# A change to a kernel

A Trainium2 kernel in raw Bass. Each change is traced through the code before it is run; then its result is given, and at the end why.

## The inputs

From the reference program:

~~~python
kernel_name = 'mk_flamingo_gated_d1_seqx_r4_ee61b5'
~~~

The reference program's inputs, by name, type and shape:

~~~text
x: float32 [4, 512, 256]
ctx_1024: float32 [4, 512, 256]
g_xattn: float32 [1]
g_ffn: float32 [1]
L0_xattn_W_proj: float32 [256, 256]
L0_xattn_b_proj: float32 [256]
L0_ffn_Wg: float32 [8, 256]
L0_ffn_W1: float32 [8, 512, 256]
L0_ffn_W2: float32 [8, 512, 256]
L0_ffn_W3: float32 [8, 256, 512]
~~~

## The kernel

This version passes the check below. Parts that the changes do not touch are left out, as marked.

~~~python
from contextlib import ExitStack
import numpy as np
import concourse.bass as bass
from concourse import mybir
F32 = mybir.dt.float32
BF16 = mybir.dt.bfloat16
F16 = mybir.dt.float16
U32 = mybir.dt.uint32
I32 = mybir.dt.int32
ALU = mybir.AluOpType
ACT = mybir.ActivationFunctionType
AX = mybir.AxisListType
P = 128
B, T, D = 4, 512, 256
H, HD, WINDOW = 16, 16, 64
E, FI, TOPK = 8, 512, 2
NTOK = B * T
TPB = T // P
NT = NTOK // P
DB, FB = D // P, FI // P
EPS = 1e-5
Q_SCALE = 1.0 / HD ** 0.5
QUAD = 32
BAND = QUAD + 2 * WINDOW
PARTS = 6 * HD
ROWS = PARTS + 3
GROUP = 4
NG = H // GROUP
SLOTS_OF = (((0, 1, 2), (3, 5), (4,)), ((2, 3, 4), (1, 5), (0,)))
NEG = -1e30
REGION = NTOK + P
NTILES = NTOK * TOPK // P + E - 1
SPARE = E - 1
DROWS = SPARE + 1
ROW = D + 2
CHUNK = DB * FI
NCHUNKS = 3 * E
X_SCALE = 2.0 ** 11
SPLIT_ORDER = [chunk for i in range(E) for chunk in ((0, i), (1 + i // (E // 2), i % (E // 2)))]
SPLIT_ORDER += [(w, e) for w in (1, 2) for e in range(E // 2, E)]
STAGED = [i for i, (w, _) in enumerate(SPLIT_ORDER) if w]
PLACES = 6
def stage_of(i):
    n = STAGED.index(i)
    return n % PLACES, n // PLACES + 1, STAGED[n - PLACES] if n >= PLACES else None
C_ID, C_MS, C_MT = 0, P, P + 3 * BAND
C_UP = C_MT + 2 * P
C_ONE = C_UP + P
NCB = C_ONE + P
F_ID, F_ONE = 0, P
C_IOTA, C_REG = 2 * P, 2 * P + E
C_TILE = C_REG + E
C_DEST = C_TILE + NTILES
C_HALF = C_DEST + NT
C_P = C_HALF + NTILES
NCF = C_P + 1
SHEADS = [(0, 3), (3, 3), (6, 2)]
NS = DB * len(SHEADS)
def max_unit(i):
    half, i = divmod(i, NS * TPB // 2)
    k, n = SHEADS[i % len(SHEADS)]
    return i // len(SHEADS), range(DB * k + half, DB * (k + n) + half - 1, DB)
P_BUFS = 3
def constants():
# ... lines 65 to 67 left out
    for kind in range(3):
# ... lines 69 to 95 left out
    pad[:, :, D] = (NTOK + spare[:, None] * P + p[None, :]).astype(np.int32).view(np.float32)
    return c, np.ascontiguousarray(cb), pad
SCAN_UNIT = ((8, 9, 10, 11, 12, 13, 14, 15), (2, 4, 12, 13, 14, 15), (2, 4, 6, 7, 9, 10, 11, 12, 13, 14))
SCANS = [(b, v) for b, units in enumerate(SCAN_UNIT) for v in units]
PREPARE = ({1: ["kpart1", "ln1"], 2: ["xn"], 3: ["ksplit", "qturn"], 6: ["qpart1"], 7: ["qsplit"], 8: ["xbias"], 9: ["even"]},
           {6: ["ln1"], 7: ["xn"], 8: ["kpart1", "qturn"], 9: ["ksplit", "qpart1"], 10: ["qsplit"], 11: ["even"],
            12: ["xbias"]})
def heads_of(g):
    first = DB * GROUP * (g % 2) + g // 2
    return range(first, first + DB * GROUP - 1, DB)
def prepare(b, names):
    made = {"even": ("stack", b, 0), "kpart1": ("part1", b, 0), "ksplit": ("split", b, 0), "qpart1": ("part1", b, 1), "qsplit": ("split", b, 1)}
    return [made.get(name, (name, b)) for name in names]
def schedule():
    steps = [("ln1", 0), ("xn", 0), ("qturn", 0), ("part1", 0, 0), ("split", 0, 0), ("part1", 0, 1), ("split", 0, 1),
             ("stack", 0, 0), ("part1", 1, 0), ("split", 1, 0), ("vcopy", 0)]
    smax = [("smax", 0, u) for u in range(NS * TPB)]
    steps += smax[0:10] + [("ln1", 1)] + smax[10:]
    steps += [("mrow", 0), ("mturn", 0), ("xn", 1), ("qturn", 1), ("part1", 1, 1), ("split", 1, 1), ("stack", 1, 0),
              ("stack", 1, 1), ("bias",)]
    second = {4: [("vcopy", 1), ("xbias", 0)], 6: [("xbias", 1)]}
    splits = 0
    for b in range(B):
        first, last = (5, 13) if b == 0 else (0, 12)
        taken = 0
        for v in range(4 * NG):
            due = taken
            if b + 1 < B and first <= v:
                due = min(NS * TPB, -(-NS * TPB * (v + 1 - first) // (last - first)))
            banks = [("smax", b + 1, u) for u in range(taken, due)]
            taken = due
            steps.append(("score", b, v, 0))
            if b == B - 1 and splits:
                steps.append(("wlow", splits - 1))
            steps += banks[0:1]
# ... lines 131 to 151 left out
            if b < B - 1:
                steps += [("wscan", i) for i in range(NCHUNKS) if SCANS[i] == (b, v)]
                again = [i for i in range(NCHUNKS) if SCANS[i] == (b, v) or b == 1 and v == 0 and SCANS[i][0] == 0]
                steps += [("wload", i + E) for i in again if i + E < NCHUNKS and (b or not again)]
                if b == B - 2:
                    steps += {15: [("wpower",)]}.get(v, [])
            else:
                steps += {0: [("wturn",)], 1: [("wcast",)]}.get(v, [])
                if v >= 2:
                    steps.append(("whigh", splits))
                    splits += 1
            if b == B - 2 and v == 8:
                steps.append(("wstage",))
            if b + 2 < B:
                steps += prepare(b + 2, PREPARE[b].get(v, []))
            if b == 0:
                steps += second.get(v, [])
    steps.append(("pv", B - 1, 4 * NG - 1))
    steps.append(("yout", B - 1, NG - 1))
    b = B - 1
    highs, lows = iter(range(splits, NCHUNKS)), iter(range(splits - 1, NCHUNKS))
    last = ["high", "low", ("yturn", b, NG - 1), ("ynorm", b, NG - 1), ("pturn", b, 0), ("pturn", b, 1), "high", "high", "high",
            "low", ("proj", b, 0), ("proj", b, 1), ("ln2", b, 0), ("ln2", b, 1), ("xn2", b, 0), ("gturn", b, 0), ("xn2", b, 1),
            "high", ("gate", b, 0), ("gturn", b, 1), ("gate", b, 1), ("top2", b, 0), ("gates", b, 0), ("rank", b, 0),
            ("send", b, 0), "high", "high", ("scores2", b), ("top2", b, 1), ("gates", b, 1), ("rank", b, 1), ("send", b, 1),
            ("table",)]
    for step in last:
        steps.append(("whigh", next(highs)) if step == "high" else ("wlow", next(lows)) if step == "low" else step)
    steps += [("whigh", i) for i in highs] + [("wlow", i) for i in lows]
    return steps
def by_scalar(step):
    return step[1] < B - 2 or step[1] == B - 1 and step[:3] != ("pturn", B - 1, 0)
def routed(b, part):
    if b == B - 1:
        return TPB // 2 * part, TPB // 2 * (part + 1), b + part
    return 0, TPB, b
def post(b, v):
    steps = [[], [("yturn", b, NG - 1), ("ynorm", b, NG - 1)], [("pturn", b, 0), ("pturn", b, 1)],
             [("proj", b, 0), ("proj", b, 1)], [("ln2", b, 0)], [("xn2", b, 0)], [("gturn", b, 0), ("gturn", b, 1)],
             [("gate", b, 0), ("gate", b, 1)], [("top2", b, 0)], [("rank", b, 0), ("gates", b, 0), ("send", b, 0)]]
    if b == B - 2:
        at = {1: [("yturn", b, NG - 1), ("ynorm", b, NG - 1)], 2: [("pturn", b, 0)], 3: [("proj", b, 0), ("pturn", b, 1)],
              4: [("proj", b, 1)], 5: [("ln2", b, 0)], 6: [("xn2", b, 0)], 8: [("gturn", b, 0)], 9: [("gate", b, 0), ("gturn", b, 1)],
              10: [("gate", b, 1)], 11: [("top2", b, 0)], 13: [("rank", b, 0), ("gates", b, 0), ("send", b, 0)]}
        steps = [at.get(v, []) for v in range(4 * NG)]
    return steps[v] if v < len(steps) else []
def build(nc, x, ctx_in, ctx_t, g_xattn, g_ffn, wp, bp, wg, w1, w2, w3, cst, cstb, pad, ones, out, xs):
    steps = schedule()
    pm_use, freed = {}, {}
    counts = {"pm_free": 0, "ts_ready": 0}
    for step in steps:
        if step[0] in ("wturn", "wcast", "mturn", "yturn", "pturn", "proj", "gturn", "gate", "rank"):
            pm_use[step] = len(pm_use) + 1
            by = "ts_ready" if step[0] in ("pturn", "gturn") and by_scalar(step) else "pm_free"
            counts[by] += 1
            freed[step] = counts[by]
    with ExitStack() as stack:
        def sb(name, shape, dt=F32):
            return stack.enter_context(nc.sbuf_tensor(name, shape, dt))
        def bank(name, n=1):
            return stack.enter_context(nc.psum_tensor(name, [P, 512 * n], F32))
        def sem(name):
            return stack.enter_context(nc.semaphore(name))
        CF, CB = sb("CF", [P, NCF]), sb("CB", [P, NCB], BF16)
        X = sb("X", [P, NT, D])
        C = sb("C", [P, 2, TPB, D])
        VA = sb("VA", [P, 2, TPB, H, 2 * HD])
        XN = sb("XN", [P, TPB, DB, HD, H // DB])
        PART = sb("PART", [P, 2, 3, DB, T], BF16)
        RES = sb("RES", [P, DB, T])
        QS = sb("QS", [P, 2, H, T], BF16)
        KS = sb("KS", [P, 2, H, T], BF16)
        PR = sb("PR", [P, P_BUFS, GROUP, 2 * P])
        W1S = sb("W1S", [P, 1 + E, CHUNK])
        CT = W1S[:, 0, :].rearrange("p (b t) -> p b t", b=DB)
        WRAW = W1S[:, 1:1 + E, :]
        WP, WG, BT = sb("WP", [P, DB, D]), sb("WG", [P, DB, E]), sb("BT", [P, D])
        YS = sb("YS", [P, T])
        YN = sb("YN", [P, TPB, D])
        YR = sb("YR", [P, TPB, GROUP])
        TS = sb("TS", [P, 2, DB, P])
        XR = sb("XR", [P, TPB, TOPK, ROW])
        XRH = [XR[:, :, k, 0:D].bitcast(F16) for k in range(TOPK)]
        XRB = XR[:, :, :, 0:D].bitcast(F16)
# ... lines 236 to 238 left out
        VE, RS, HALF = sb("VE", [P, 2, TPB]), sb("RS", [P, B, TPB]), sb("HALF", [P, TPB])
        VE2, RS2 = sb("VE2", [P, TPB]), sb("RS2", [P, TPB])
        GT = sb("GT", [P, 2])
        TG = sb("TG", [P, 2])
        MX, MR = sb("MX", [P, 2, TPB, H]), sb("MR", [P, TPB, H])
        MS = sb("MS", [P, TPB, 3, H], BF16)
        MT = sb("MT", [3 * H, 2, T], BF16)
        SC = sb("SC", [P, TPB, E])
        M8, I8 = sb("M8", [P, TPB, 8]), sb("I8", [P, TPB, 8], U32)
        IDF = sb("IDF", [P, TPB, TOPK])
        OH = sb("OH", [P, TOPK, TPB, E])
        PICK = sb("PICK", [P, TPB, E])
        AB, AC = sb("AB", [P, TPB, E], BF16), sb("AC", [P, TPB + 1, E], BF16)
        DF = sb("DF", [P, TPB])
        EX = sb("EX", [P, TPB])
        G2 = sb("G2", [P, TPB, TOPK])
        SLOT, HIT = sb("SLOT", [P, TPB, E]), sb("HIT", [P, TPB, E])
        POSF, POS = sb("POSF", [P, TPB, TOPK]), sb("POS", [P, TPB, TOPK], U32)
        MXW, MW = sb("MXW", [P, 3, E]), sb("MW", [P, 3])
        WE = sb("WE", [P, 3], I32)
        EM, DG = sb("EM", [3, 1]), sb("DG", [3, 3])
        WE2 = sb("WE2", [P, 3])
        UP = sb("UP", [P, 3], I32)
        DOWN = sb("DOWN", [P, 3])
        PPOS = sb("PPOS", [1, E], I32)
        CNT, TIL, END = sb("CNT", [P, E]), sb("TIL", [P, E], I32), sb("END", [P, E])
        TILF, ONE8 = sb("TILF", [P, E]), sb("ONE8", [P, E])
        late = VA[0:1, 0, :, :, :].rearrange("p t h c -> p (t h c)")
        PAST, BEF = (late[:, NTILES * E * i:NTILES * E * (i + 1)].rearrange("p (j e) -> p j e", e=E) for i in range(2))
        TE, TB, TR = sb("TE", [1, NTILES]), sb("TB", [1, NTILES]), sb("TR", [1, NTILES])
        TX, TN = sb("TX", [1, 3, NTILES], I32), sb("TN", [1, NTILES], I32)
        XG = sb("XG", [P, NTILES, 2])
        WF = [W1S[:, :, :].rearrange("p e i -> p (e i)").bitcast(F16),
              KS[:, :, :, :].rearrange("p a h t -> p (a h t)").bitcast(F16),
              QS[:, :, :, :].rearrange("p a h t -> p (a h t)").bitcast(F16)]
        arena = VA[:, :, :, :, :].rearrange("p a t h c -> p (a t h c)")
        parts = PART[:, :, :, :, :].rearrange("p s n b t -> p (s n b t)").bitcast(F32)
        STAGE = [XN[:, :, :, :, :].rearrange("p t b c h -> p (t b c h)")] + [
            parts[:, CHUNK * i:CHUNK * (i + 1)] for i in range(3)] + [
            C[:, i, :, :].rearrange("p t d -> p (t d)") for i in range(2)]
        SIL = arena[:, 0:2 * FI].rearrange("p (n i) -> p n i", n=2)
        HS = arena[:, 2 * FI:4 * FI].rearrange("p (n i) -> p n i", n=2)
        HH = arena[:, 4 * FI:8 * FI].bitcast(F16).rearrange("p (n s i) -> p n s i", n=4, s=2)
        arena2 = PR[:, :, :, :].rearrange("p a h t -> p (a h t)")
        XT = arena2[:, 0:4 * D].bitcast(F16).rearrange("p (n s b t) -> p n s b t", n=4, s=2, b=DB)
        YO = arena2[:, 4 * D:8 * D].rearrange("p (n d) -> p n d", n=4)
        YX, GS = YN[:, 0:2, :], YN[:, 2, 0:NTILES]
        HT = [half.bitcast(F16).rearrange("p (n s b t) -> p n s b t", n=2, s=2, b=FB)[:, i]
              for half in (W1S[:, E, :], arena2[:, 8 * D:12 * D]) for i in range(2)]
        PT = [bank("PT0"), bank("PT1")]
        PS = [bank("PS0"), bank("PS1")]
        PK = [bank("PK0"), bank("PK1")]
        PY = bank("PY")
        PM = bank("PM")
        tail = {("pturn", B - 1, 0): PT[0], ("pturn", B - 1, 1): PT[1], ("proj", B - 1, 0): PS[0],
                ("proj", B - 1, 1): PS[1], ("gturn", B - 1, 0): PK[0], ("gturn", B - 1, 1): PK[1],
                ("gate", B - 1, 0): PM, ("gate", B - 1, 1): PY,
                ("rank", B - 1, 0): PT[0], ("rank", B - 1, 1): PT[1]}
        for half in range(2):
            tail["pturn", B - 2, half] = tail["gturn", B - 2, half] = PT[half]
# ... lines 299 to 305 left out
        def bank_of(step):
            return tail.get(step, turns.get(step, PM))
        def ts_of(step):
            if step[1] >= B - 2:
                return tail_ts[step[2]]
            return TS if step[2] == 0 else C[:, step[1] % 2, 0:2, :].rearrange("p t (b q) -> p t b q", b=DB)
        P1, P2 = [PT[0], PS[0]], [PT[1], PS[1]]
        PYO = [PY, PM]
# ... lines 314 to 320 left out
        var_ready, rstd_ready, var2_ready, rstd2_ready = (sem(n) for n in (
            "var_ready", "rstd_ready", "var2_ready", "rstd2_ready"))
        ct_in = [sem(f"ct_in{b}") for b in range(B)]
        xn_ready, q_turned, v_ready, x_biased = sem("xn_ready"), sem("q_turned"), sem("v_ready"), sem("x_biased")
# ... lines 325 to 327 left out
        first_in, ts_ready = sem("k_first_in"), sem("ts_ready")
        s_ready, max_taken = sem("s_ready"), sem("max_taken")
        mrow_ready = sem("mrow_ready")
        mrow_in = [sem("mrow_in0"), sem("mrow_in1")]
        k_ready, exp_ready, pv_done = sem("k_ready"), sem("exp_ready"), sem("pv_done")
        y_out = sem("y_out")
        pm_full, pm_free = sem("pm_full"), sem("pm_free")
        xn2_ready, sel_ready, pos_ready, sent = sem("xn2_ready"), sem("sel_ready"), sem("pos_ready"), sem("sent")
        rows_copied = sem("rows_copied")
        diff_ready, ediff_ready = sem("diff_ready"), sem("ediff_ready")
        ends_ready = sem("ends_ready")
        w_raw_in = [sem(f"w_raw_in{e}") for e in range(E)]
        stage_in = [sem(f"stage_in{i}") for i in range(PLACES)]
        w_scanned, w_power, em_ready, scales_ready, w_high, w_low = (sem(n) for n in (
            "w_scanned", "w_power", "em_ready", "scales_ready", "w_high", "w_low"))
        gates_ready = sem("gates_ready")
        xhigh_ready, xlow_ready = sem("xhigh_ready"), sem("xlow_ready")
        table_ready, tile_admitted = sem("table_ready"), sem("tile_admitted")
        xt_in = [sem(f"xt_in{i}") for i in range(4)]
        xg_in = [sem(f"xg_in{i}") for i in range(8)]
        ht_in = [sem(f"ht_in{i}") for i in range(4)]
        f_h1, f_sil, f_h2, f_hs, f_high, f_low, f_y, f_yo = (sem(n) for n in (
            "f_h1", "f_sil", "f_h2", "f_hs", "f_high", "f_low", "f_y", "f_yo"))
        f_gate, f_cross = sem("f_gate"), sem("f_cross")
        x_out, silu_loaded = sem("x_out"), sem("silu_loaded")
        f_added = [sem("f_added0"), sem("f_added1")]
        ident = CF[:, F_ID:F_ID + P]
        ident_b = CB[:, C_ID:C_ID + P]
        block = stack.enter_context(nc.Block())
        def raw(i):
            w, e = SPLIT_ORDER[i]
            return WRAW[:, e, :] if w == 0 else STAGE[stage_of(i)[0]]
        def keys_of(t, j):
            lo = P * t + QUAD * j - WINDOW
            return max(0, -lo), min(BAND, T - lo), lo
        def max_bank(i):
            return PS[i % 2], i - 1
        def queries_of(kt):
            lo, hi = max(0, P * kt - WINDOW), min(T, P * kt + P + WINDOW)
            return lo, hi, lo - (P * kt - WINDOW)
        def stack_part(queue, b, side, part, slots, half):
            if part == 0:
                queue.wait_ge(part1_ready[side], b + 1)
            else:
                queue.wait_ge(parts_ready[side], 2 * b + part)
            for slot in slots:
                queue.dma_start((KS, QS)[side][slot:PARTS:PARTS // HD, b % 2, half:H:DB, :],
                                PART[:, side, part, half, :]).then_inc(stack_in[side][half], 16)
        def stacks_landed(engine, b, side, half):
            if side == 0:
                engine.wait_ge(first_in, 96)
            if side == 1 or b > 0:
                engine.wait_ge(stack_in[side][half], 96 * (b + side))
        def pad_rows(queue, experts):
            queue.wait_ge(ends_ready, 1)
            for e in experts:
                row = queue.value_load(PPOS[0:1, e:e + 1], min_val=e * REGION, max_val=e * REGION + NTOK)
                queue.dma_start(xs[bass.ds(row, P), :], pad[e]).then_inc(spare_out, 16)
        @block.sync
        def _(sp):
            def load_x(b):
                sp.dma_start(X[:, b * TPB:(b + 1) * TPB, :], x[b * T:(b + 1) * T, :].rearrange(
                    "(t p) d -> p t d", p=P)).then_inc(x_in[b], 16)
            def load_ctx(b):
                sp.dma_start(C[:, b % 2, :, :], ctx_in[b * T:(b + 1) * T, :].rearrange(
                    "(t p) d -> p t d", p=P)).then_inc(ctx_in_ready[b], 16)
            def load_turned(b):
                sp.dma_start(CT[:, :, :], ctx_t[:, :, b * T:(b + 1) * T]).then_inc(ct_in[b], 16)
            def stage(i):
                w, e = SPLIT_ORDER[i]
                sp.dma_start(STAGE[stage_of(i)[0]], (w1, w2, w3)[w][:, e].rearrange(
                    "p b i -> p (b i)")).then_inc(stage_in[stage_of(i)[0]], 16)
            load_x(0)
            sp.dma_start(CF[:, :], cst[:, :]).then_inc(const_in, 16)
            load_turned(0)
            sp.dma_start(CB[:, :].bitcast(I32), cstb[:, :]).then_inc(cb_in, 16)
            for step in steps:
# ... lines 405 to 409 left out
                elif step[0] == "wstage":
                    sp.wait_ge(q_turned, 4 * B)
                    stage(STAGED[0])
                    for side in range(2):
                        for half in range(2):
                            stacks_landed(sp, B - 1, side, half)
                    for i in STAGED[1:4]:
                        stage(i)
                    sp.wait_ge(v_ready, B)
                    sp.wait_ge(ts_ready, freed["gturn", B - 3, 1])
                    sp.wait_ge(pm_free, freed["gate", B - 3, 1])
                    for i in STAGED[4:PLACES]:
                        stage(i)
                elif step[0] == "whigh" and SPLIT_ORDER[step[1]][0] > 0:
                    n = STAGED.index(step[1]) + PLACES
                    if n < len(STAGED):
                        sp.wait_ge(w_low, step[1] + 1)
                        stage(STAGED[n])
                if step[0] == "split" and step[2] == 0 and step[1] + 1 < B:
                    b = step[1]
                    if b > 1:
                        sp.wait_ge(parts_ready[0], 2 * b + 1)
                        load_turned(b + 1)
                elif step == ("stack", 0, 0):
                    for part, slots in enumerate(SLOTS_OF[0]):
                        if part == 0:
                            sp.wait_ge(part1_ready[0], 1)
                        else:
                            sp.wait_ge(parts_ready[0], part)
                        for slot in slots:
# ... lines 440 to 487 left out
            def row_of(j):
                return sp.value_load(TX[0:1, 0, j:j + 1], min_val=0, max_val=(E * REGION + (SPARE - 1) * P))
            def load(j, row):
                sp.dma_start_transpose(XT[:, j % 4, :, :, :].rearrange("p s b t -> p (s b) t"),
                                       xs[bass.ds(row, P), 0:D].bitcast(F16)).then_inc(xt_in[j % 4], 16)
            def turn_h(j):
                if j >= 4:
                    sp.wait_ge(f_y, j - 3)
                sp.wait_ge(f_low, j + 1)
                sp.dma_start_transpose(HT[j % 4][:, :, :, :].rearrange("p s b t -> p (s b) t"),
                                       HH[:, j % 4, :, :].rearrange("p s i -> p (s i)")).then_inc(ht_in[j % 4], 16)
            for j in range(4):
                load(j, row_of(j))
            for j in range(NTILES):
                row = row_of(j + 4) if j + 4 < NTILES else None
                turn_h(j)
                if row is not None:
                    load(j + 4, row)
            sp.wait_ge(x_out, 16 * (B + 1))
            for r in range(2):
                sp.wait_ge(f_added[r], 16 * ((NTILES + 1 - r) // 2))
        @block.gpsimd
        def _(pool):
            done = [0]
            def chain(ins):
                done[0] += 1
                ins.then_inc(pool_step, 1)
                pool.wait_ge(pool_step, done[0])
# ... lines 516 to 519 left out
            for step in steps:
                kind = step[0]
                if kind == "ln1":
                    b = step[1]
                    pool.wait_ge(var_ready, b + 1)
                    pool.tensor_tensor(RS[:, b, :], VE[:, b % 2, :], HALF[:, :], ALU.pow).then_inc(rstd_ready, 1)
                elif kind == "vcopy":
                    b = step[1]
                    pool.wait_ge(ctx_in_ready[b], 16)
                    if b == 0:
                        pool.memset(VA[:, :, :, :, HD:2 * HD], 1.0).then_inc(setup_done, 1)
                    if b >= 2:
                        pool.wait_ge(pv_done, 16 * (b - 1))
                    pool.tensor_copy(VA[:, b % 2, :, :, 0:HD], C[:, b % 2, :, :].rearrange(
                        "p t (h c) -> p t h c", h=H)).then_inc(v_ready, 1)
# ... lines 535 to 549 left out
                                       ALU.add).then_inc(x_biased, 1)
                elif kind == "ln2":
                    b = step[1]
                    t0, t1, n = routed(*step[1:])
                    pool.wait_ge(var2_ready, n + 1)
                    pool.tensor_tensor(RS2[:, t0:t1], VE2[:, t0:t1], HALF[:, t0:t1], ALU.pow).then_inc(rstd2_ready, 1)
                    pool.dma_start(out[b * T + t0 * P:b * T + t1 * P, :].rearrange("(t p) d -> p t d", p=P),
                                   X[:, TPB * b + t0:TPB * b + t1, :]).then_inc(x_out, 16)
                elif kind == "gturn" and step[2] == 1 and step[1] < B - 1:
                    b = step[1]
                    pool.wait_ge(xlow_ready, b + 1)
                    pool.tensor_copy(XRH[1][:, :, D:2 * D], XRH[0][:, :, D:2 * D]).then_inc(rows_copied, 1)
                elif kind == "send":
                    b = step[1]
                    t0, t1, n = routed(*step[1:])
                    pool.wait_ge(pos_ready, n + 1)
                    pool.wait_ge(gates_ready, n + 1)
# ... lines 567 to 573 left out
            def scatter(j):
                before = pool.value_load(TX[0:1, 2, j:j + 1], min_val=16, max_val=16 * NTILES) if j else None
                pool.wait_ge(f_yo, j + 1)
                if j >= 2:
                    pool.wait_ge(f_added[j % 2], 16 * (j // 2))
                if j:
                    pool.wait_ge(f_added[(j + 1) % 2], before)
                pool.sem_inc(tile_admitted, 1)
                pool.indirect_dma_start(out[:, :], bass.IndirectOffsetOnAxis(XG[:, j, 0:1].bitcast(U32), 0),
                                        YO[:, j % 4, :], None, compute_op=ALU.add).then_inc(f_added[j % 2], 16)
            pool.wait_ge(table_ready, 1)
            pool.wait_ge(x_out, 16 * (B + 1))
            for j in range(NTILES):
                scatter(j)
        @block.scalar
        def _(act):
            for step in steps:
                kind = step[0]
                if kind in ("pturn", "gturn") and by_scalar(step):
                    act.wait_ge(pm_full, pm_use[step])
                    if step[1] < B - 2 and step[2] == 1:
                        act.wait_ge(v_ready, step[1] + 3)
                    nc.scalar.activation(ts_of(step)[:, :, :, :], bank_of(step)[:, :].rearrange(
                        "p (t b q) -> p t b q", t=2, b=DB), ACT.Copy).then_inc(ts_ready, 1)
                if kind == "part1":
                    b, side = step[1:]
                    for half in range(2 if b else 0):
                        stacks_landed(act, b - 1, side, half)
                    if side == 0:
# ... lines 603 to 621 left out
                elif kind == "score":
# ... lines 623 to 626 left out
                    if n >= P_BUFS and pair == 0:
                        act.wait_ge(pv_done, n - P_BUFS + 1)
                    act.wait_ge(k_ready, 2 * n + pair + 1)
                    nc.scalar.activation(
# ... lines 631 to 633 left out
                elif kind == "yout":
                    b, g = step[1:]
                    act.wait_ge(pv_done, 16 * b + 4 * g + 4)
                    if b + g > 0:
                        before = 4 * b + g - 1
                        act.wait_ge(pm_free, freed["yturn", before // NG, before % NG])
                    nc.scalar.activation(YS[:, :], PY[:, :], ACT.Copy).then_inc(y_out, 1)
                elif kind == "gturn":
# ... lines 642 to 652 left out
                elif kind == "whigh":
                    i = step[1]
                    w, e = SPLIT_ORDER[i]
                    if i == 0:
                        act.wait_ge(scales_ready, 1)
                    if i == STAGED[0]:
                        act.wait_ge(k_ready, 32 * (B - 1))
                    if i == 2 * E:
                        act.wait_ge(k_ready, 32 * B)
                    if w == 0:
                        if e >= 1:
                            act.wait_ge(w_low, SPLIT_ORDER.index((0, e - 1)) + 1)
                    else:
                        act.wait_ge(stage_in[stage_of(i)[0]], 16 * stage_of(i)[1])
                    nc.scalar.activation(WF[w][:, 2 * CHUNK * e:2 * CHUNK * e + CHUNK], raw(i), ACT.Copy,
                                         scale=UP[:, w:w + 1].bitcast(F32)).then_inc(w_high, 1)
                elif kind == "top2":
                    t0, t1, n = routed(*step[1:])
                    act.wait_ge(diff_ready, n + 1)
                    nc.scalar.activation(EX[:, t0:t1], DF[:, t0:t1], ACT.Exp).then_inc(ediff_ready, 1)
            act.wait_ge(gates_ready, B + 1)
            nc.scalar.activation(EX[:, 0:1], HALF[:, 0:1], ACT.Silu).then_inc(silu_loaded, 1)
            pad_rows(act, range(E // 2, E))
            def beside(j):
                row = act.value_load(TX[0:1, 0, j:j + 1], min_val=0, max_val=(E * REGION + (SPARE - 1) * P))
                act.dma_start(XG[:, j, :], xs[bass.ds(row, P), D:D + 2]).then_inc(xg_in[j % 8], 16)
            def silu(j):
                act.wait_ge(f_h1, j + 1)
                nc.scalar.activation(SIL[:, j % 2, :], P1[j % 2][:, :], ACT.Silu, scale=DOWN[:, 0:1]).then_inc(f_sil, 1)
            def high(j):
                act.wait_ge(f_hs, j + 1)
                if j >= 4:
                    act.wait_ge(ht_in[j % 4], 16 * (j // 4))
                nc.scalar.activation(HH[:, j % 4, 0, :], HS[:, j % 2, :], ACT.Copy).then_inc(f_high, 1)
            def cross(j):
                act.wait_ge(f_y, j + 1)
                act.wait_ge(f_gate, j + 1)
                if j >= 2:
                    act.wait_ge(f_yo, j - 1)
                nc.scalar.activation(YX[:, j % 2, :], PYO[j % 2][:, D:2 * D], ACT.Copy,
                                     scale=GS[:, j:j + 1]).then_inc(f_cross, 1)
# ... lines 694 to 710 left out
        def _(dve):
            done = [0]
            use = [0]
            def chain(ins):
                done[0] += 1
                ins.then_inc(dve_step, 1)
                dve.wait_ge(dve_step, done[0])
            def pm_used():
                use[0] += 1
                dve.wait_ge(pm_full, pm_use[("yturn",) + step[1:] if step[0] == "ynorm" else step])
            def table():
                chain(nc.vector.tensor_scalar(TIL[:, :], CNT[:, :], 1.0 / P, (P - 1) / P - (P - 1) / (2 * P),
                                              ALU.mult, ALU.add))
# ... lines 724 to 743 left out
            for step in steps:
# ... lines 745 to 783 left out
                elif kind == "smax":
# ... lines 785 to 788 left out
                    nc.vector.tensor_reduce(
                        MX[:, b % 2, t, heads.start:heads.stop:DB],
                        max_bank(i)[0][:, 0:nh * BAND].rearrange("p (h c) -> p h c", h=nh),
                        AX.X, ALU.max).then_inc(max_taken, 1)
                elif kind == "mrow":
                    b = step[1]
                    m = MX[:, b % 2, :, :]
                    dve.wait_ge(max_taken, NS * 4 * (b + 1))
                    chain(nc.vector.tensor_scalar(MS[:, :, 0, :], m, -1.0, None, ALU.mult))
                    chain(nc.vector.scalar_tensor_tensor(out=MR[:, :, :], in0=m, scalar=-1.0, in1=MS[:, :, 0, :],
# ... lines 799 to 832 left out
                elif kind == "ln2":
# ... lines 834 to 840 left out
                    chain(last)
                    nc.vector.tensor_scalar(VE2[:, t0:t1], MV2[:, t0:t1, 1], EPS, None, ALU.add).then_inc(var2_ready, 1)
                elif kind == "xn2":
                    b = step[1]
# ... lines 845 to 974 left out
            def product(j):
                dve.wait_ge(f_sil, j + 1)
                dve.wait_ge(f_h2, j + 1)
                nc.vector.scalar_tensor_tensor(out=HS[:, j % 2, :], in0=P2[j % 2][:, :], scalar=DOWN[:, 1:2],
                                               in1=SIL[:, j % 2, :], op0=ALU.mult, op1=ALU.mult).then_inc(f_hs, 1)
                dve.wait_ge(f_high, j + 1)
                nc.vector.tensor_tensor(HH[:, j % 4, 1, :], HS[:, j % 2, :], HH[:, j % 4, 0, :],
                                        ALU.subtract).then_inc(f_low, 1)
            def gate(j):
                dve.wait_ge(xg_in[j % 8], 16 * (j // 8 + 1))
                nc.vector.tensor_scalar(GS[:, j:j + 1], XG[:, j, 1:2], DOWN[:, 2:3], None, ALU.mult).then_inc(f_gate, 1)
            def gated(j):
                if j >= 4:
                    dve.wait_ge(f_added[j % 2], 16 * ((j - 4) // 2 + 1))
                dve.wait_ge(f_cross, j + 1)
                dve.wait_ge(f_gate, j + 1)
                nc.vector.scalar_tensor_tensor(out=YO[:, j % 4, :], in0=PYO[j % 2][:, 0:D], scalar=GS[:, j:j + 1],
                                               in1=YX[:, j % 2, :], op0=ALU.mult, op1=ALU.add).then_inc(f_yo, 1)
            for j in range(NTILES + 3):
                if j < NTILES:
                    product(j)
                    gate(j)
                if j >= 3:
                    gated(j - 3)
        @block.tensor
        def _(pe):
            last_use = [0]
            def pm_take(step):
                if last_use[0]:
                    pe.wait_ge(pm_free, last_use[0])
                last_use[0] = freed[step]
            def keep_warm(n, bank_=PY):
                for _ in range(n):
                    nc.tensor.matmul(bank_[:, :], ident_b, CB[:, 0:512], start=True, stop=True)
            idle = {("pv", B - 1, 4 * NG - 1): (3, PK[0]), ("yturn", B - 1, NG - 1): (3, PK[0]),
                    ("pturn", B - 1, 1): (3, PK[0]), ("proj", B - 1, 1): (10, PK[0]), ("gturn", B - 1, 1): (3, PS[0])}
            pe.wait_ge(const_in, 16)
            for before, step in zip([None] + steps, steps + [None]):
                if before in idle:
                    keep_warm(*idle[before])
                if step is None:
                    break
                kind = step[0]
                if kind == "qturn":
                    b = step[1]
                    if b:
                        pe.wait_ge(parts_ready[1], 2 * b - 1)
                    if b >= 3:
                        pe.wait_ge(ts_ready, freed["gturn", b - 3, 1])
                        pe.wait_ge(pm_free, freed["gate", b - 3, 1])
                    for t in range(TPB):
                        pe.wait_ge(xn_ready, 4 * b + t + 1)
                        for blk in range(DB):
                            last = nc.tensor.transpose(PT[blk][:, t * P:(t + 1) * P],
                                                       XN[:, t, blk, :, :].rearrange("p c h -> p (c h)"), ident)
                        last.then_inc(q_turned, 1)
                elif kind == "smax":
                    b, (t, heads) = step[1], max_unit(step[2])
                    if step == ("smax", 0, 0):
                        pe.wait_ge(cb_in, 16)
                        keep_warm(6)
                        pe.wait_ge(parts_ready[1], 2)
                        keep_warm(10)
                    if step[2] % (NS * TPB // 2) == 0:
                        for side in range(2):
                            stacks_landed(pe, b, side, step[2] // (NS * TPB // 2))
                    mask = CB[:, C_MS + BAND * (0 if t == 0 else 2 if t == TPB - 1 else 1):][:, 0:BAND]
                    left = 2 * QUAD if t == 0 else QUAD
                    right = BAND - (2 * QUAD if t == TPB - 1 else QUAD)
                    i = NS * TPB * b + step[2]
                    nh = len(heads)
                    bank_, taken = max_bank(i)
                    if taken > 0:
                        pe.wait_ge(max_taken, taken)
                    s = bank_[:, 0:nh * BAND].rearrange("p (h c) -> p h c", h=nh)
                    for n, (c0, c1) in enumerate(((0, left), (right, BAND))):
# ... lines 1051 to 1100 left out
                elif kind == "pv":
# ... lines 1102 to 1111 left out
                    for h in range(GROUP):
                        last = nc.tensor.matmul(PY[QUAD * h:QUAD * (h + 1), lo:hi],
                                                VA[:, b % 2, kt, heads_of(g)[h], :],
                                                PR[:, n % P_BUFS, h, 0:hi - lo], start=(kt == 0),
                                                stop=(kt == TPB - 1), skip_group_check=True)
                    last.then_inc(pv_done, 1)
                elif kind == "yturn":
                    b, g = step[1:]
# ... lines 1120 to 1124 left out
                elif kind in ("pturn", "gturn"):
                    b, half = step[1:]
                    if kind == "pturn":
                        pe.wait_ge(pm_free, freed["yturn", b, NG - 1])
                        if b + 2 < B:
                            pe.wait_ge(parts_ready[1], 2 * (b + 2) + 1)
                    else:
                        pe.wait_ge(xn2_ready, 4 * b + (2 * half + 2 if b == B - 1 else 4))
                        if b < B - 2:
                            pe.wait_ge(ts_ready, freed["pturn", b, 1])
                            pe.wait_ge(pm_free, freed["proj", b, 1])
                    for t in range(2):
                        src = YN[:, 2 * half + t, :] if kind == "pturn" else XN2[:, 2 * half + t, :]
# ... lines 1138 to 1141 left out
                elif kind in ("proj", "gate"):
                    if step in (("proj", 0, 0), ("gate", 0, 0)):
                        pe.wait_ge(w_in, 32)
                    turn = ("pturn" if kind == "proj" else "gturn", step[1], step[2])
                    pe.wait_ge(ts_ready if by_scalar(turn) else pm_free, freed[turn])
                    if bank_of(step) is PM and step not in tail:
                        pm_take(step)
# ... lines 1149 to 1168 left out
            def expert(j):
                return pe.value_load(TX[0:1, 1, bass.ds(j, 1)], min_val=0, max_val=E - 1)
            def products(bank_, turned, blocks, w, e, n, done):
                pairs = [(blk, s, t) for blk in range(blocks) for s, t in ((0, 0), (0, 1), (1, 0))]
                for i, (blk, s, t) in enumerate(pairs):
                    last = nc.tensor.matmul(bank_[:, 0:n], turned[:, s, blk, :],
                                            WF[w][:, bass.ds(e * (2 * CHUNK) + t * CHUNK + blk * n, n)],
                                            start=(i == 0), stop=(i == len(pairs) - 1))
                last.then_inc(done, 1)
            def output_products(bank_, turned, e):
                w = WF[2][:, bass.ds(e * (2 * CHUNK), 2 * CHUNK)].rearrange("p (t k) -> p t k", t=2)
                both = bank_[:, :].rearrange("p (t d) -> p t d", t=2)
                for blk in range(FB):
                    nc.tensor.matmul(both, turned[:, 0, blk, :], w[:, :, blk * D:(blk + 1) * D], start=(blk == 0),
                                     stop=False, skip_group_check=True)
                    last = nc.tensor.matmul(both[:, 1, :], turned[:, 1, blk, :], w[:, 0, blk * D:(blk + 1) * D],
                                            start=False, stop=(blk == FB - 1), skip_group_check=True)
                last.then_inc(f_y, 1)
            def hidden(j, r, e):
                pe.wait_ge(xt_in[r % 4], 4 * (j - r % 4) + 16)
                products(P1[r % 2], XT[:, r % 4], DB, 0, e, FI, f_h1)
                products(P2[r % 2], XT[:, r % 4], DB, 1, e, FI, f_h2)
            def outputs(j, r, e):
                pe.wait_ge(ht_in[r % 4], 4 * (j - r % 4) + 16)
                output_products(PYO[r % 2], HT[r % 4], e)
# ... lines 1194 to 1196 left out
            keep_warm(8)
            pe.wait_ge(w_low, SPLIT_ORDER.index((2, E // 2)))
            first = [expert(j) for j in range(3)]
            hidden(0, 0, first[0])
# ... lines 1201 to 1203 left out
            def steady(j, r, again=True):
                e_next, e = expert(j + 3), expert(j)
                pe.wait_ge(f_hs, j + 2)
                hidden(j + 3, r + 3, e_next)
                if again:
                    pe.wait_ge(f_yo, j - 1)
                outputs(j, r, e)
# ... lines 1211 to 1223 left out
_OUT = (B, T, D)
def kernel(**inputs):
# ... lines 1226 to 1228 left out
    def rows(w, blocks):
        w = np.swapaxes(w, -1, -2)
        w = w.reshape(*w.shape[:-2], blocks, P, w.shape[-1])
        return np.ascontiguousarray(np.moveaxis(w, -2, 0))
# ... lines 1233 to 1252 left out
    args = {k: nc.dram_tensor(k, v.shape, mybir.dt.from_np(v.dtype), kind="ExternalInput").ap()
            for k, v in arrays.items()}
    out = nc.dram_tensor("out", (NTOK + DROWS * P, D), F32, kind="ExternalOutput").ap()
    xs = nc.dram_tensor("xs", (E * REGION + SPARE * P, ROW), F32, kind="Internal").ap()
# ... lines 1257 to 1260 left out
~~~

## The check

Each version is built for the chip and then run in the instruction-level simulator with its race detector on. The run must end, and the outputs must be finite and agree with the reference within bounds. A version can fail by a data race, a semaphore race, a deadlock, NaN or inf, wrong values, a read of memory that it has not written, or a refusal by the build. The simulator fills memory that was never written with NaN and refuses most reads of bytes that still belong to an earlier tile.

## Change 1, to the kernel above

~~~diff
--- before.py
+++ after.py
@@ -42,7 +42,7 @@
 PLACES = 6
 def stage_of(i):
     n = STAGED.index(i)
-    return n % PLACES, n // PLACES + 1, STAGED[n - PLACES] if n >= PLACES else None
+    return (n % PLACES, n // PLACES + 1) if n < 2 * PLACES else (n - PLACES, 1)
 C_ID, C_MS, C_MT = 0, P, P + 3 * BAND
 C_UP = C_MT + 2 * P
 C_ONE = C_UP + P
@@ -110,8 +110,8 @@
     steps = [("ln1", 0), ("xn", 0), ("qturn", 0), ("part1", 0, 0), ("split", 0, 0), ("part1", 0, 1), ("split", 0, 1),
              ("stack", 0, 0), ("part1", 1, 0), ("split", 1, 0), ("vcopy", 0)]
     smax = [("smax", 0, u) for u in range(NS * TPB)]
-    steps += smax[0:10] + [("ln1", 1)] + smax[10:]
-    steps += [("mrow", 0), ("mturn", 0), ("xn", 1), ("qturn", 1), ("part1", 1, 1), ("split", 1, 1), ("stack", 1, 0),
+    steps += smax[0:10] + [("ln1", 1)] + smax[10:16] + [("xn", 1)] + smax[16:]
+    steps += [("mrow", 0), ("mturn", 0), ("qturn", 1), ("part1", 1, 1), ("split", 1, 1), ("stack", 1, 0),
               ("stack", 1, 1), ("bias",)]
     second = {4: [("vcopy", 1), ("xbias", 0)], 6: [("xbias", 1)]}
     splits = 0
@@ -171,10 +171,10 @@
     b = B - 1
     highs, lows = iter(range(splits, NCHUNKS)), iter(range(splits - 1, NCHUNKS))
     last = ["high", "low", ("yturn", b, NG - 1), ("ynorm", b, NG - 1), ("pturn", b, 0), ("pturn", b, 1), "high", "high", "high",
-            "low", ("proj", b, 0), ("proj", b, 1), ("ln2", b, 0), ("ln2", b, 1), ("xn2", b, 0), ("gturn", b, 0), ("xn2", b, 1),
-            "high", ("gate", b, 0), ("gturn", b, 1), ("gate", b, 1), ("top2", b, 0), ("gates", b, 0), ("rank", b, 0),
-            ("send", b, 0), "high", "high", ("scores2", b), ("top2", b, 1), ("gates", b, 1), ("rank", b, 1), ("send", b, 1),
-            ("table",)]
+            "low", ("proj", b, 0), ("ln2", b, 0), ("proj", b, 1), ("xn2", b, 0), ("ln2", b, 1), ("gturn", b, 0), ("xn2", b, 1),
+            "high", ("gate", b, 0), ("gturn", b, 1), ("top2", b, 0), ("ediff", b, 0), ("rank", b, 0), ("gates", b, 0),
+            ("gate", b, 1), ("send", b, 0), "high", "high", ("scores2", b), ("top2", b, 1), ("ediff", b, 1), ("rank", b, 1),
+            ("gates", b, 1), ("send", b, 1), ("table",)]
     for step in last:
         steps.append(("whigh", next(highs)) if step == "high" else ("wlow", next(lows)) if step == "low" else step)
     steps += [("whigh", i) for i in highs] + [("wlow", i) for i in lows]
@@ -188,11 +188,11 @@
 def post(b, v):
     steps = [[], [("yturn", b, NG - 1), ("ynorm", b, NG - 1)], [("pturn", b, 0), ("pturn", b, 1)],
              [("proj", b, 0), ("proj", b, 1)], [("ln2", b, 0)], [("xn2", b, 0)], [("gturn", b, 0), ("gturn", b, 1)],
-             [("gate", b, 0), ("gate", b, 1)], [("top2", b, 0)], [("rank", b, 0), ("gates", b, 0), ("send", b, 0)]]
+             [("gate", b, 0), ("gate", b, 1)], [("top2", b, 0)], [("rank", b, 0), ("ediff", b, 0)], [("gates", b, 0), ("send", b, 0)]]
     if b == B - 2:
         at = {1: [("yturn", b, NG - 1), ("ynorm", b, NG - 1)], 2: [("pturn", b, 0)], 3: [("proj", b, 0), ("pturn", b, 1)],
               4: [("proj", b, 1)], 5: [("ln2", b, 0)], 6: [("xn2", b, 0)], 8: [("gturn", b, 0)], 9: [("gate", b, 0), ("gturn", b, 1)],
-              10: [("gate", b, 1)], 11: [("top2", b, 0)], 13: [("rank", b, 0), ("gates", b, 0), ("send", b, 0)]}
+              10: [("gate", b, 1)], 11: [("top2", b, 0)], 12: [("rank", b, 0), ("ediff", b, 0)], 13: [("gates", b, 0), ("send", b, 0)]}
         steps = [at.get(v, []) for v in range(4 * NG)]
     return steps[v] if v < len(steps) else []
 def build(nc, x, ctx_in, ctx_t, g_xattn, g_ffn, wp, bp, wg, w1, w2, w3, cst, cstb, pad, ones, out, xs):
@@ -263,7 +263,7 @@
         PPOS = sb("PPOS", [1, E], I32)
         CNT, TIL, END = sb("CNT", [P, E]), sb("TIL", [P, E], I32), sb("END", [P, E])
         TILF, ONE8 = sb("TILF", [P, E]), sb("ONE8", [P, E])
-        late = VA[0:1, 0, :, :, :].rearrange("p t h c -> p (t h c)")
+        late = PR[0:1, :, :, :].rearrange("p a h t -> p (a h t)")
         PAST, BEF = (late[:, NTILES * E * i:NTILES * E * (i + 1)].rearrange("p (j e) -> p j e", e=E) for i in range(2))
         TE, TB, TR = sb("TE", [1, NTILES]), sb("TB", [1, NTILES]), sb("TR", [1, NTILES])
         TX, TN = sb("TX", [1, 3, NTILES], I32), sb("TN", [1, NTILES], I32)
@@ -275,7 +275,8 @@
         parts = PART[:, :, :, :, :].rearrange("p s n b t -> p (s n b t)").bitcast(F32)
         STAGE = [XN[:, :, :, :, :].rearrange("p t b c h -> p (t b c h)")] + [
             parts[:, CHUNK * i:CHUNK * (i + 1)] for i in range(3)] + [
-            C[:, i, :, :].rearrange("p t d -> p (t d)") for i in range(2)]
+            C[:, i, :, :].rearrange("p t d -> p (t d)") for i in range(2)] + [
+            arena[:, CHUNK * i:CHUNK * (i + 1)] for i in range(4)]
         SIL = arena[:, 0:2 * FI].rearrange("p (n i) -> p n i", n=2)
         HS = arena[:, 2 * FI:4 * FI].rearrange("p (n i) -> p n i", n=2)
         HH = arena[:, 4 * FI:8 * FI].bitcast(F16).rearrange("p (n s i) -> p n s i", n=4, s=2)
@@ -337,7 +338,7 @@
         diff_ready, ediff_ready = sem("diff_ready"), sem("ediff_ready")
         ends_ready = sem("ends_ready")
         w_raw_in = [sem(f"w_raw_in{e}") for e in range(E)]
-        stage_in = [sem(f"stage_in{i}") for i in range(PLACES)]
+        stage_in = [sem(f"stage_in{i}") for i in range(len(STAGED) - PLACES)]
         w_scanned, w_power, em_ready, scales_ready, w_high, w_low = (sem(n) for n in (
             "w_scanned", "w_power", "em_ready", "scales_ready", "w_high", "w_low"))
         gates_ready = sem("gates_ready")
@@ -349,7 +350,7 @@
         f_h1, f_sil, f_h2, f_hs, f_high, f_low, f_y, f_yo = (sem(n) for n in (
             "f_h1", "f_sil", "f_h2", "f_hs", "f_high", "f_low", "f_y", "f_yo"))
         f_gate, f_cross = sem("f_gate"), sem("f_cross")
-        x_out, silu_loaded = sem("x_out"), sem("silu_loaded")
+        x_out, x_last, silu_loaded = sem("x_out"), sem("x_last"), sem("silu_loaded")
         f_added = [sem("f_added0"), sem("f_added1")]
         ident = CF[:, F_ID:F_ID + P]
         ident_b = CB[:, C_ID:C_ID + P]
@@ -361,6 +362,8 @@
             lo = P * t + QUAD * j - WINDOW
             return max(0, -lo), min(BAND, T - lo), lo
         def max_bank(i):
+            if i < NS * TPB:
+                return (PS + PT)[i % 4], i - 3
             return PS[i % 2], i - 1
         def queries_of(kt):
             lo, hi = max(0, P * kt - WINDOW), min(T, P * kt + P + WINDOW)
@@ -422,9 +425,18 @@
                         stage(i)
                 elif step[0] == "whigh" and SPLIT_ORDER[step[1]][0] > 0:
                     n = STAGED.index(step[1]) + PLACES
-                    if n < len(STAGED):
+                    if n < 2 * PLACES:
                         sp.wait_ge(w_low, step[1] + 1)
                         stage(STAGED[n])
+                elif step[0] == "ln2" and step[1] == B - 1:
+                    t0, t1, n = routed(*step[1:])
+                    sp.wait_ge(var2_ready, n + 1)
+                    sp.dma_start(out[(B - 1) * T + t0 * P:(B - 1) * T + t1 * P, :].rearrange("(t p) d -> p t d", p=P),
+                                 X[:, TPB * (B - 1) + t0:TPB * (B - 1) + t1, :]).then_inc(x_last, 16)
+                elif step == ("yout", B - 1, NG - 1):
+                    sp.wait_ge(pv_done, 16 * B)
+                    for i in STAGED[2 * PLACES:]:
+                        stage(i)
                 if step[0] == "split" and step[2] == 0 and step[1] + 1 < B:
                     b = step[1]
                     if b > 1:
@@ -503,7 +515,8 @@
                 turn_h(j)
                 if row is not None:
                     load(j + 4, row)
-            sp.wait_ge(x_out, 16 * (B + 1))
+            sp.wait_ge(x_out, 16 * (B - 1))
+            sp.wait_ge(x_last, 32)
             for r in range(2):
                 sp.wait_ge(f_added[r], 16 * ((NTILES + 1 - r) // 2))
         @block.gpsimd
@@ -553,8 +566,9 @@
                     t0, t1, n = routed(*step[1:])
                     pool.wait_ge(var2_ready, n + 1)
                     pool.tensor_tensor(RS2[:, t0:t1], VE2[:, t0:t1], HALF[:, t0:t1], ALU.pow).then_inc(rstd2_ready, 1)
-                    pool.dma_start(out[b * T + t0 * P:b * T + t1 * P, :].rearrange("(t p) d -> p t d", p=P),
-                                   X[:, TPB * b + t0:TPB * b + t1, :]).then_inc(x_out, 16)
+                    if b < B - 1:
+                        pool.dma_start(out[b * T:(b + 1) * T, :].rearrange("(t p) d -> p t d", p=P),
+                                       X[:, TPB * b:TPB * (b + 1), :]).then_inc(x_out, 16)
                 elif kind == "gturn" and step[2] == 1 and step[1] < B - 1:
                     b = step[1]
                     pool.wait_ge(xlow_ready, b + 1)
@@ -582,7 +596,8 @@
                 pool.indirect_dma_start(out[:, :], bass.IndirectOffsetOnAxis(XG[:, j, 0:1].bitcast(U32), 0),
                                         YO[:, j % 4, :], None, compute_op=ALU.add).then_inc(f_added[j % 2], 16)
             pool.wait_ge(table_ready, 1)
-            pool.wait_ge(x_out, 16 * (B + 1))
+            pool.wait_ge(x_out, 16 * (B - 1))
+            pool.wait_ge(x_last, 32)
             for j in range(NTILES):
                 scatter(j)
         @block.scalar
@@ -666,7 +681,7 @@
                         act.wait_ge(stage_in[stage_of(i)[0]], 16 * stage_of(i)[1])
                     nc.scalar.activation(WF[w][:, 2 * CHUNK * e:2 * CHUNK * e + CHUNK], raw(i), ACT.Copy,
                                          scale=UP[:, w:w + 1].bitcast(F32)).then_inc(w_high, 1)
-                elif kind == "top2":
+                elif kind == "ediff":
                     t0, t1, n = routed(*step[1:])
                     act.wait_ge(diff_ready, n + 1)
                     nc.scalar.activation(EX[:, t0:t1], DF[:, t0:t1], ACT.Exp).then_inc(ediff_ready, 1)
@@ -1007,7 +1022,7 @@
                 for _ in range(n):
                     nc.tensor.matmul(bank_[:, :], ident_b, CB[:, 0:512], start=True, stop=True)
             idle = {("pv", B - 1, 4 * NG - 1): (3, PK[0]), ("yturn", B - 1, NG - 1): (3, PK[0]),
-                    ("pturn", B - 1, 1): (3, PK[0]), ("proj", B - 1, 1): (10, PK[0]), ("gturn", B - 1, 1): (3, PS[0])}
+                    ("pturn", B - 1, 1): (3, PK[0]), ("proj", B - 1, 1): (8, PK[0]), ("gturn", B - 1, 1): (3, PS[0])}
             pe.wait_ge(const_in, 16)
             for before, step in zip([None] + steps, steps + [None]):
                 if before in idle:
@@ -1019,6 +1034,8 @@
                     b = step[1]
                     if b:
                         pe.wait_ge(parts_ready[1], 2 * b - 1)
+                    if b == 1:
+                        pe.wait_ge(max_taken, NS * TPB)
                     if b >= 3:
                         pe.wait_ge(ts_ready, freed["gturn", b - 3, 1])
                         pe.wait_ge(pm_free, freed["gate", b - 3, 1])
@@ -1028,13 +1045,15 @@
                             last = nc.tensor.transpose(PT[blk][:, t * P:(t + 1) * P],
                                                        XN[:, t, blk, :, :].rearrange("p c h -> p (c h)"), ident)
                         last.then_inc(q_turned, 1)
+                    if b == 1:
+                        keep_warm(4)
                 elif kind == "smax":
                     b, (t, heads) = step[1], max_unit(step[2])
                     if step == ("smax", 0, 0):
                         pe.wait_ge(cb_in, 16)
                         keep_warm(6)
                         pe.wait_ge(parts_ready[1], 2)
-                        keep_warm(10)
+                        keep_warm(17)
                     if step[2] % (NS * TPB // 2) == 0:
                         for side in range(2):
                             stacks_landed(pe, b, side, step[2] // (NS * TPB // 2))
~~~

### Trace

1. Hunks in order.
- `stage_of`: 12 reused places become 6 reused plus 4 new.
- `schedule`: `xn 1` moves inside batch 0's `smax`. The tail is reordered and an `ediff` step is added.
- `post`: `ediff` is added and `gates`/`send` shift.
- `late`: moves from VA to PR.
- `STAGE`: four chunks of `arena` (VA) are added, and `stage_in` is lengthened.
- `x_last` is a new semaphore.
- `max_bank`: PS and PT, four deep, for i < 24.
- SP: new `ln2` output DMAs, and new stages at the last `yout`. The SP and Pool end waits are changed.
- ACT: exp moves to `ediff`.
- PE: a `max_taken` wait before `qturn 1`, and changed warm-up counts.

2. Stage arithmetic. `SPLIT_ORDER` has 24 entries. Indices 0..15 alternate w=0 and staged, and 16..23 are (1,4..7) then (2,4..7). STAGED = 1,3,5,7,9,11,13,15,16..23, which is 16 entries. n=0 gives (0,1), n=6 gives (0,2), n=11 (chunk 19) gives (5,2), n=12 (chunk 20) gives (6,1), and n=15 (chunk 23) gives (9,1). STAGE has 1+3+2+4 = 10 entries and `stage_in` has 16-6 = 10. `arena` is 2·4·16·32 = 4096 floats, exactly four chunks of 1024. Every place index is in range. On SP, `if n < 2 * PLACES` issues n=6..11 and the `yout` branch issues 12..15, so each chunk is loaded once.

3. Are VA's old readers finished when the stages land? SP does `sp.wait_ge(pv_done, 16 * B)`, which is 64. Each of the 4·16 `pv` steps increments once on its last matmul, and matmuls complete in order. The last `vcopy` precedes its `pv` through `v_ready`. The old `late` in VA would have been hit, and it has been moved. Closed.

4. `late` in PR. NTILES = 32+7 = 39, so two arrays of 312 floats occupy PR[0, 0:624] of 3072. The PR readers are the `pv` matmuls, and DVE reaches `table` after `yturn` of the last group, whose `pm_full` follows all of `pv` on PE. XT covers arena2[0:1024] and is loaded from rows in TX, which `table` makes. The SP wait before `row_of(0)` is in left-out lines, but a TX read needs the table's result. Nothing printed breaks this.

5. `max_bank`. NS = 6, so units 0..23 use PS0, PS1, PT0, PT1. Unit 4 needs `max_taken` ≥ 1 (unit 0, same bank). Unit 14 uses PT0 and waits 11, so unit 10 is done. Unit 23 waits 20, so unit 19 is done. Unit 24 uses PS0 and waits 23, which covers unit 20. Unit 25 uses PS1 and waits 24, which covers 21. The order holds across the switch.
PT held batch 0's turned queries, but `pe.wait_ge(parts_ready[1], 2)` precedes unit 0. `qturn 1` rewrites PT only after `max_taken` ≥ 24. `keep_warm(4)` writes PY in PE order before any `pv`. Closed.

6. Does `xn 1` inside `smax` deadlock? It needs `ln1 1`, placed after unit 9, and XN free after `qturn 0`, both earlier. PE's units 16..23 wait only on `max_taken` and stacks. DVE can finish `xn 1` and continue. No cycle.

7. Tail order. PE, DVE and ACT all walk the same `steps`. `rank B-1,0` is in PT0 and now precedes `gate B-1,1` in PY. `pm_use` and `freed` are computed from the new list, so the counts follow. Exp waits `diff_ready` from `top2`, which is still earlier, and `gates` follows `ediff` everywhere: v 9 then 10, v 12 then 13, and in `last`. `ln2 B-1,0` touches tiles 0..1, supplied by `proj B-1,0`. No reversed pair is found.

8. Output DMAs. Pool now issues b=0..2, so `x_out` reaches 48 = 16·(B-1). SP issues two, so `x_last` reaches 32. SP waits `var2_ready` ≥ 4 then 5, and the increment comes after the chained statistics on finished X. Both Pool and SP wait full totals. The scatter-adds follow both. Closed.

9. New life of VA as stage against `SIL`, `HS`, `HH`. Place 6 (chunk 20) is arena[0:1024], and `SIL = arena[:, 0:2 * FI]` is arena[0:1024] too. Place 7 is HS, and places 8, 9 are HH. Readers of the staged bytes are `whigh` (ACT) and `wlow`. The stage-reuse guard `sp.wait_ge(w_low, step[1] + 1)` shows that `wlow` still needs the raw chunk.
HS is written by DVE's `product` and HH by ACT after `f_hs` and by `product`; if `wlow` is on DVE, as the DVE-side subtraction pattern suggests (its body is left out), a DVE-queue order exists there.

10. Is `silu(0)` ordered after `wlow(20)`? ACT runs `act.wait_ge(f_h1, j + 1)` and writes `SIL[:, 0, :]` = arena[0:512]. `f_h1` = 1 comes from `hidden(0)`, which PE starts after `pe.wait_ge(w_low, SPLIT_ORDER.index((2, E // 2)))`. That index is 16+4 = 20, so lows 0..19 are complete. Low 20 would be the 21st increment.
ACT's own order does not cover `wlow(20)`.

11. Could another wait close it? Counting the schedule: batch 3 issues highs 0..13 and lows 0..12. `last` has seven highs (14..20) and two lows (13, 14). Lows 15..23 come after `("table",)`. So `gates_ready`, `ends_ready` and `table_ready` precede low 15, and neither they nor what is built on them for the first four tiles (TX, their XT loads, `pad_rows`) implies low 20. `hidden(0)` also needs `xt_in`, fed by those same early events. `f_hs` and `f_low` for tile 0 come after `silu(0)`.
PE lines 1194 to 1196 and 1201 to 1203 and ACT lines 694 to 710 are left out. They are unchanged, and before this change SIL had no overlap with a stage, so SIL gave no reason for a wait there. The visible 20-count exists to let `hidden` begin before w index 2's last four chunks are ready.

12. How close in time: low 20 starts right after low 19, reading 1024 fp32 elements per partition. `hidden(0)` issues six 512-column matmuls before `f_h1`. The two spans are near each other, and the race needs no overlap of timing if order is judged by semaphores. `silu(1)` writes arena[512:1024], the other half of the same chunk. If `silu(0)` did land early, the low part of w[2][4] would be wrong, but the unordered access comes first.

13. Weighing. Banks, counts, output DMAs, `late` and the reordered tail hold in the printed lines. The weak place is place 6 against SIL: an ACT write of arena[0:512] after `w_low` ≥ 20, against `wlow(20)`'s read of arena[0:1024]. Only an unseen wait could close it. The forecast is a data race in SBUF.

Verdict before the run: it fails with a data race (chance of passing: 30 in 100).

### Result

The version failed with a data race.

~~~text
RaceCondition: Single-core race (core 0)
WRITE(VA) without proper synchronization with prior op READ(VA) which is DVE instruction #520, but this WRITE is only synchronized with DVE instructions through #519.
Prior Instruction I-4396 : DVE TensorScalarPtr wait:S[w_high]>=21 out=[dt.float16@QS_set+9216:[[16384, 128], [1, 1024]]] in=[dt.float32@VA_set:[[4096, 128], [1, 1024]], dt.float32@UP_set+2:[[3, 128], [1, 1]], dt.float16@QS_set+8192:[[16384, 128], [1, 1024]]] op0=AluOpType.mult reverse0=False op1=AluOpType.subtract reverse1=False apply_transpose=False is_tensor_scalar_addr=False is_scalar_tensor_tensor=True is_tensor_tensor_scan=False negate_second_output=False  update:S[w_low]++1
Current Instruction I-2537 : ACT Activation wait:S[f_h1]>=1 out=[dt.float32@VA_set:[[4096, 128], [1, 512]]] in=[dt.float32@PT0_set:[[512, 128], [1, 512]], 0, dt.float32@DOWN_set:[[3, 128], [1, 1]], 0] func=ActivationFunctionType.Silu  update:S[f_sil]++1
~~~

## Trying a fix

Step 10 found it: I-4396, `wlow` of chunk 20 (`w_high` ≥ 21), reads VA[0:1024], while I-2537, `silu(0)`, writes VA[0:512]. DVE #519 is the twentieth low, #520 the twenty-first. ACT must wait for `w_low` ≥ 21; a wait inside `silu(0)` leaves `hidden`'s earlier start intact.

~~~diff
--- before.py
+++ after.py
@@ -693,4 +693,6 @@
                 act.dma_start(XG[:, j, :], xs[bass.ds(row, P), D:D + 2]).then_inc(xg_in[j % 8], 16)
             def silu(j):
+                if j == 0:
+                    act.wait_ge(w_low, SPLIT_ORDER.index((2, E // 2)) + 1)
                 act.wait_ge(f_h1, j + 1)
                 nc.scalar.activation(SIL[:, j % 2, :], P1[j % 2][:, :], ACT.Silu, scale=DOWN[:, 0:1]).then_inc(f_sil, 1)
~~~

With 21 lows counted, both halves of `SIL` are free before `silu(0)` and `silu(1)`. ACT has already issued every `whigh`, so the new wait forms no cycle. `HS` is written by DVE after all its lows, and `f_hs` carries that order to the `HH` writes on ACT. The remaining risk is a fault later in the expert loop that this race hid, perhaps through `late` in PR; the printed lines show none. Chance of passing: 90 in 100.

The patched version failed with a data race.

~~~text
RaceCondition: Single-core race (core 0)
WRITE(VA) without proper synchronization with prior op READ(VA) which is DVE instruction #521, but this WRITE is only synchronized with DVE instructions through #520.
Prior Instruction I-4399 : DVE TensorScalarPtr wait:S[w_high]>=22 out=[dt.float16@QS_set+11264:[[16384, 128], [1, 1024]]] in=[dt.float32@VA_set+1024:[[4096, 128], [1, 1024]], dt.float32@UP_set+2:[[3, 128], [1, 1]], dt.float16@QS_set+10240:[[16384, 128], [1, 1024]]] op0=AluOpType.mult reverse0=False op1=AluOpType.subtract reverse1=False apply_transpose=False is_tensor_scalar_addr=False is_scalar_tensor_tensor=True is_tensor_tensor_scan=False negate_second_output=False  update:S[w_low]++1
[cut]
~~~

### A second try, on top of the first

The first cause was right and its fault is gone, but the patch fell short. The prior op, I-4399, is DVE #521: `wlow` of chunk 21, which reads VA[1024:2048] after `w_high` ≥ 22. The writer's line is cut, but printed code writes those bytes after staging only through `HS`, so it is most likely `product(0)` on DVE. Its wait on `f_sil` carries just `w_low` ≥ 21, DVE #520; the check does not count queue order between two DVE instructions, so the first forecast leaned on an order it does not accept. `HH` repeats the slip over chunks 22 and 23. All four places need their low part finished. Waiting for `NCHUNKS` lows before `silu(0)` supplies that, since `f_sil` passes it to `product` and `f_hs` to `high`.

~~~diff
--- before.py
+++ after.py
@@ -694,5 +694,5 @@
             def silu(j):
                 if j == 0:
-                    act.wait_ge(w_low, SPLIT_ORDER.index((2, E // 2)) + 1)
+                    act.wait_ge(w_low, NCHUNKS)
                 act.wait_ge(f_h1, j + 1)
                 nc.scalar.activation(SIL[:, j % 2, :], P1[j % 2][:, :], ACT.Silu, scale=DOWN[:, 0:1]).then_inc(f_sil, 1)
~~~

All 24 lows then precede `silu(0)`, and through `f_sil` and `f_hs` every write of `SIL`, `HS` and `HH`. Each low also waited for its high, so the ACT reads of places 6 to 9 are covered. `w_low` reaches 24 from the step list alone, one increment per chunk, and no low depends on `silu`, so no cycle forms. What remains is an unrelated later fault in the expert loop, which neither run reached. Chance of passing: 90 in 100.

The patched version passed the check.

The pass confirms that 24 lows before `silu(0)` satisfy the check; the patched version was not run on a chip. The fault is cured with more order than needed: `SIL` itself needs 21 lows, so the overlap of `silu(0)` with lows 21 to 23 is given up. A wait for 21 lows in `silu(0)` and one for all 24 in `product(0)` would be finer, but no run tested them. The second try's sentence that `HH` repeats the slip is not borne out by a run. `high(0)` waits for `f_hs`, which DVE raises after every low in its queue, and the messages count DVE instructions "through" a number, so that wait probably covered chunks 22 and 23 already. The early staging stays.

## Why change 1 failed

The order a reused buffer needs comes from its last reader. The rule here is the code's own count: a wait for `SPLIT_ORDER.index((2, E // 2))` lows covers chunks up to 19 and none of the four laid in `arena`. Before the change the same PE wait was harmless, because no stage lay in VA.

The second fault has the same rule on another range: `HS` lies over chunk 21, so its writer needs 22 lows. By the first try's message, the write there was ordered only through the low of chunk 20. The line that names the writer is cut; that it is `product(0)` on DVE is inferred from the printed code. If so, a place later in the DVE queue did not count as order for this check, and no run shows whether a chip could meet a fault between those two DVE instructions. `HH` lies over chunks 22 and 23 and needs 23 and 24 lows, an order that `f_hs` can carry.

On a chip the engines synchronize only through semaphores, so an early SiLU write could corrupt a low part not yet made. Whether timing would allow it was not run.

The trace in hindsight. The forecast was right, with the exact pair. Steps 10 and 11 decided it: a count of 20 leaves low 20 open, and the early table and gate events do not imply it.

These two side statements are false. Step 1: "12 reused places become 6 reused plus 4 new"; there were 6 places for 16 chunks, then 6 used twice and 4 used once. Step 6: "units 16..23 wait only on `max_taken` and stacks"; the stack wait is printed only for units 0 and 12.

Step 9 guessed that `wlow` is on DVE, which the messages confirm, and let "a DVE-queue order" stand for `HS`. The first try's forecast did the same, and its run, read with the inferred writer, shows that the check wants a semaphore there. The patched version supplies it through `f_sil`. Step 11 rested on left-out PE and ACT lines; the first message settles that no wait in them closed the pair. Step 12's "low 20 starts right after low 19" is a timing guess that no run shows.

To carry over. When staging buffers are laid over later-phase scratch, follow the order that each later writer's waits carry, directly or through another engine, and see that it covers the last read of the range it overwrites. Under this check, do so even where that read and the write are both on DVE.
